# A change to a kernel

A Trainium2 kernel in Tile. Each change is traced through the code before it is run; then its result is given, and at the end why.

## The inputs

From the reference program:

~~~python
kernel_name = 'mk_conv_attn_hybrid_d2_conv_nchw256_b1f00c'
~~~

The reference program's inputs, by name, type and shape:

~~~text
x: float32 [4, 256, 64, 64]
L0_conv_w_in: float32 [256, 256]
L0_conv_w_out: float32 [256, 256]
L0_conv_w_gate: float32 [256, 256]
L0_conv_b_gate: float32 [256]
L0_conv_ln_g: float32 [256]
L0_conv_ln_b: float32 [256]
L0_conv_m_in_w: float32 [1024, 256]
L0_conv_m_conv_w: float32 [512, 4]
L0_conv_m_conv_b: float32 [512]
L0_conv_m_xproj_w: float32 [48, 512]
L0_conv_m_dt_w: float32 [512, 16]
L0_conv_m_dt_b: float32 [512]
L0_conv_m_Alog: float32 [512, 16]
L0_conv_m_D: float32 [512]
L0_conv_m_out_w: float32 [256, 512]
L1_attn_W_in: float32 [1160, 256]
L1_attn_conv_w: float32 [640, 4]
L1_attn_conv_b: float32 [640]
L1_attn_dt_bias: float32 [8]
L1_attn_A_log: float32 [8]
L1_attn_Dp: float32 [8]
L1_attn_gnorm_w: float32 [512]
L1_attn_norm_w: float32 [256]
L1_attn_W_out: float32 [256, 512]
L1_ffn_gate_w: float32 [256, 8]
L1_ffn_gate_b: float32 [8]
L1_ffn_w1: float32 [8, 256, 1024]
L1_ffn_b1: float32 [8, 1024]
L1_ffn_w2: float32 [8, 1024, 256]
L1_ffn_b2: float32 [8, 256]
~~~

## The kernel

This version passes the check below. Parts that the changes do not touch are left out, as marked.

~~~python
from contextlib import ExitStack
import concourse.bass as bass
import concourse.tile as tile
from concourse import mybir
from concourse.masks import make_identity
from concourse._compat import with_exitstack
F32 = mybir.dt.float32
U32 = mybir.dt.uint32
AF = mybir.ActivationFunctionType
ALU = mybir.AluOpType
AX = mybir.AxisListType
PSUM = bass.MemoryType.PSUM
DRAM = bass.MemoryType.DRAM
P = 128
T = 256
Q = 128
NS = T // Q
C = 256
DI = 512
KC = C // P
KD = DI // P
NST = 16
SQ = 4
R = P // SQ
NG = DI // R
DTR = 16
NH = 8
HD = 64
N2 = 64
TAPS = 4
DTK = 32
# ... lines 32 to 34 left out
ROW = C + 1
@with_exitstack
def tile_conv_attn_hybrid(ctx: ExitStack, tc: tile.TileContext, a: dict, out: bass.AP, cap: int, st: int):
    nc = tc.nc
    mm = nc.tensor.matmul
    act = nc.scalar.activation
    tt = nc.vector.tensor_tensor
    ts = nc.vector.tensor_scalar
    x = a["x"]
    NB, _, L = x.shape
    NCH = L // T
# ... lines 46 to 48 left out
    def nm(s):
        return f"{s}_{next(names)}"
    const = ctx.enter_context(tc.tile_pool(name="const", bufs=1))
# ... lines 52 to 55 left out
    ident = const.tile([P, P], F32, name="ident")
# ... lines 57 to 62 left out
    one_c = column(1.0)
    eps5_c = column(1e-5)
    EPS = 1.1920928955078125e-07
    epsb_c = column(EPS * 1e-5)
    def mixers(es):
        wp = es.enter_context(tc.tile_pool(name="weights", bufs=1))
        dram2 = es.enter_context(tc.tile_pool(name="dram2", bufs=3, space=DRAM))
        wk = es.enter_context(tc.tile_pool(name="work", bufs=1))
        pw = es.enter_context(tc.tile_pool(name="pw", bufs=1, space=PSUM))
        pu = es.enter_context(tc.tile_pool(name="pu", bufs=1, space=PSUM))
        py_p = es.enter_context(tc.tile_pool(name="py", bufs=1, space=PSUM))
# ... lines 74 to 78 left out
        def work(shape, tag, bufs=1):
            return wk.tile(shape, F32, name=nm(tag), tag=tag, bufs=bufs)
        def bank_a():
            return pw.tile([P, 512], F32, name=nm("bank_a"), tag="a", bufs=2)
        def bank_b():
            return pw.tile([P, 512], F32, name=nm("bank_b"), tag="b", bufs=1)
        def bank_c():
            return pw.tile([P, 512], F32, name=nm("bank_c"), tag="c", bufs=2)
# ... lines 87 to 99 left out
        m_cb = load("m_conv_b")
# ... lines 101 to 103 left out
        neg_a0 = load("m_Alog")
# ... lines 105 to 109 left out
        s_in = load("W_in", nc.scalar)
        s_cw = load("conv_w", nc.scalar)
        s_cb = load("conv_b", nc.scalar)
# ... lines 113 to 132 left out
        mean_c = filled(1.0 / C, [P, P], "mean_c")
        mean_d = filled(1.0 / DI, [P, P], "mean_d")
        ones = filled(1.0, [P, P], "ones")
# ... lines 136 to 142 left out
        before = mask("before", -1, -1, 1)
        after = mask("after", -1, 1, -1)
        def diagonal(scales, name):
            rows, n = scales.shape
# ... lines 147 to 150 left out
        diag_d0 = diagonal(m_d, "diag_d0")
        diag_d1 = diagonal(s_d, "diag_d1")
        diag_bc = diagonal(s_cwbc, "diag_bc")
        sum4 = wp.tile([P, R], F32, name="sum4", tag="sum4")
# ... lines 155 to 162 left out
        taps_m = taps(m_cw, "taps_m")
        taps_x = taps(s_cw, "taps_x")
# ... lines 165 to 199 left out
        nc.scalar.copy(m_inb, pt_s[:, : 2 * KD])
        for k in range(KC):
            ts(m_in[:, k], m_in[:, k], ln_g[:, k : k + 1], None, ALU.mult)
        g_cen = g_w
        pt_s = bank_a()
        for k in range(KC):
            mm(pt_s[:, :NE], mean_c, g_w[:, k], start=k == 0, stop=k == KC - 1)
        for k in range(KC):
            tt(g_cen[:, k], g_w[:, k], pt_s[:, :NE], ALU.subtract)
# ... lines 209 to 222 left out
                nc.scalar.dma_start(
                    buf_d[r : r + P * k, :].rearrange("(p k) w -> p (k w)", p=P), zeros[:, : k * ROW]
                )
            nc.scalar.dma_start(ans_d[NSLOT : NSLOT + 1, :], zeros[0:1, :C])
        SETS = "natural_log_exp_and_others"
# ... lines 228 to 235 stand in the diff
        def mean_square(src, mean, sq, bank):
            nk = sq.shape[1]
            act(sq, src, AF.Square)
            pv = bank()
            for k in range(nk):
                mm(pv[:, :T], mean, sq[:, k], start=k == 0, stop=k == nk - 1)
            return pv[:, :T]
        def centred(src, tag, bank):
            pm = bank()
            for k in range(KC):
                mm(pm[:, :T], mean_c, src[:, k], start=k == 0, stop=k == KC - 1)
            xc = work([P, KC, T], f"xc{tag}")
            tt(xc, src, pm[:, None, :T].to_broadcast([P, KC, T]), ALU.subtract)
            return xc, mean_square(xc, mean_c, work([P, KC, T], "sq", 2), bank)
        def over_channels(t):
            return t[:, None, :].to_broadcast([P, KC, T])
        def halo(raw, tag, first):
            if first:
                nc.gpsimd.memset(raw[:, :, : TAPS - 1], 0.0)
            else:
                nc.gpsimd.tensor_copy(raw[:, :, : TAPS - 1], carry[tag])
        def keep(raw, tag):
            tail = work([raw.shape[0], raw.shape[1], TAPS - 1], f"tail_{tag}", 2)
            nc.gpsimd.tensor_copy(tail, raw[:, :, T:])
            carry[tag] = tail
        def spread_rows(d):
# ... lines 262 to 268 stand in the diff
            for k in range(TAPS):
                nc.sync.dma_start(
                    t[k * R : (k + 1) * R], d[j * SQ : (j + 1) * SQ, :, k : k + T].rearrange("g c l -> c g l")
                )
            return t
        def convolve(raw4, weights, j, dst, bias, bank):
            pi = bank()[:, :T]
            for i in range(SQ):
                mm(pi[i * R : (i + 1) * R], weights[:, j * SQ + i], raw4[:, i], start=True, stop=True)
            act(dst, pi, AF.Identity, bias=bias[:, j : j + 1])
        def scratch(shape, tag):
# ... lines 280 to 309 stand in the diff
                    for m in range(2):
                        j = mp * 2 + m
# ... lines 312 to 388 stand in the diff
                for q in range(SQ):
# ... lines 390 to 507 stand in the diff
                    mm(po[:, m], w_res[:, k, m * P : (m + 1) * P], xin[:, k], start=k == 0, stop=False)
                for k in range(KC):
# ... lines 510 to 542 stand in the diff
                    o = DI + (mp * 2 + m) * P
# ... lines 544 to 552 stand in the diff
                for k in range(KC):
                    mm(
                        pd[:, s * NH : (s + 1) * NH],
                        xn[:, k, s * Q : (s + 1) * Q],
                        s_in[:, k, o : o + NH],
                        start=k == 0,
                        stop=k == KC - 1,
# ... lines 560 to 625 stand in the diff
                    mm(seg, after, cum[:, i * hh : (i + 1) * hh], start=True, stop=True)
                    act(decay[:, i * hh : (i + 1) * hh], seg.rearrange("p (h l) -> p h l", h=hh), AF.Exp)
                seg = bank_c()
                for g, hs in enumerate(halves):
# ... lines 630 to 647 stand in the diff
                xdt = work([P, NH, HD], "xdt")
                tt(
                    xdt,
                    px.rearrange("p (h d) -> p h d", h=NH),
# ... lines 652 to 658 stand in the diff
                for j in range(KD):
                    mm(po[:, j], diag_d1[:, j], xs[:, j, sl], start=j == 0, stop=False, skip_group_check=True)
                for h in range(NH):
                    mm(half(h), xdt[:, h], decay[:, h], start=False, stop=False, skip_group_check=True)
# ... lines 663 to 671 stand in the diff
                new = work([P, hh, HD], "state", 2)
# ... lines 673 to 686 stand in the diff
                    mm(po[:, m], s_out[:, k, m * P : (m + 1) * P], sz[:, k], start=k == 0, stop=k == KD - 1)
            t2 = work([P, KC, T], "t2")
# ... lines 689 to 695 stand in the diff
                    nc.tensor.transpose(pr[:, s, k * P : (k + 1) * P], t2[:, k, s * Q : (s + 1) * Q], ident)
            pl = bank_c()
            for s in range(NS):
                for k in range(KC):
                    mm(
                        pl[:, s * NE : (s + 1) * NE],
                        t2[:, k, s * Q : (s + 1) * Q],
                        g_cen[:, k],
                        start=k == 0,
                        stop=k == KC - 1,
                    )
            stats = work([P, NS, nc.vector.BN_STATS_DIM], "stats", 2)
            mv = work([P, NS, nc.vector.BN_AGGR_DIM], "mv", 2)
# ... lines 709 to 723 stand in the diff
                return t[:, :, None].to_broadcast([P, NS, NE])
            def along(t):
                return t[:, None].to_broadcast([P, NS, NE])
            ex = small("ex")
            tt(ex, pl[:, : NS * NE].rearrange("p (s e) -> p s e", s=NS), rstd.to_broadcast([P, NS, NE]), ALU.mult)
            tt(ex, ex, along(g_b), ALU.add)
            r = work([P, 6, NS], "red", 2)
            top, den, best, pos, slot, kept = (r[:, i] for i in range(6))
# ... lines 732 to 738 stand in the diff
            nc.vector.tensor_reduce(top, ex, AX.X, ALU.max)
            nc.vector.tensor_copy(row[:, :, C], top)
            hot = small("hot")
            tt(hot, ex, per(top), ALU.is_equal)
# ... lines 743 to 749 stand in the diff
                mm(o, before, hot[:, s], start=True, stop=False)
# ... lines 751 to 759 stand in the diff
            nc.vector.tensor_reduce(slot, hot, AX.X, ALU.add)
            ts(kept, pos, float(cap), None, ALU.is_lt)
            tt(slot, slot, pos, ALU.add)
            ts(slot, slot, float(-NSLOT), None, ALU.add)
            tt(slot, slot, kept, ALU.mult)
# ... lines 765 to 770 stand in the diff
                    out_offset=bass.IndirectOffsetOnAxis(ap=dest_all[:, i0 + s : i0 + s + 1], axis=0),
                    in_=row[:, s],
                    in_offset=None,
# ... lines 774 to 822 stand in the diff
        pt_p = es.enter_context(tc.tile_pool(name="pt", bufs=2, space=PSUM))
        ph_p = es.enter_context(tc.tile_pool(name="ph", bufs=4, space=PSUM))
        po_p = es.enter_context(tc.tile_pool(name="po", bufs=2, space=PSUM))
        cp = es.enter_context(tc.tile_pool(name="expert_const", bufs=1))
        one_row = cp.tile([1, P], F32, name="one_row")
# ... lines 828 to 831 left out
        for e in range(NE):
            w1 = wp.tile([P, KC, FF], F32, name=nm("w1"), tag="w1")
            nc.sync.dma_start(w1, a["w1"][e].rearrange("(k p) f -> p k f", p=P))
            w2 = wp.tile([P, KF, C], F32, name=nm("w2"), tag="w2")
            nc.sync.dma_start(w2, a["w2"][e].rearrange("(k p) d -> p k d", p=P))
            b1 = wp.tile([P, KF], F32, name=nm("b1"), tag="b1")
            nc.sync.dma_start(b1, a["b1"][e])
            b2 = wp.tile([1, C], F32, name=nm("b2"), tag="b2")
            nc.sync.dma_start(b2, a["b2"][e : e + 1])
            for r in range(e * cap, (e + 1) * cap, st):
                rows = wk.tile([P, nj, ROW], F32, name=nm("rows"), tag="rows", bufs=3)
                nc.sync.dma_start(rows, buf_d[r : r + st].rearrange("(j p) w -> p j w", p=P))
                xt = wk.tile([P, KC, st], F32, name=nm("xt"), tag="xt")
                for k in range(KC):
                    pt = pt_p.tile([P, st], F32, name=nm("pt"), tag="pt")
                    for j in range(nj):
                        nc.tensor.transpose(pt[:, j * P : (j + 1) * P], rows[:, j, k * P : (k + 1) * P], ident)
                    nc.vector.tensor_copy(xt[:, k], pt)
                hid = wk.tile([P, KF, st], F32, name=nm("hid"), tag="hid")
# ... lines 851 to 871 left out
                nc.vector.copy_predicated(fixed, ok, zero[:, None].to_broadcast([P, nj, C]))
                nc.scalar.dma_start(ans_d[r : r + st].rearrange("(j p) d -> p j d", p=P), fixed)
    def combine(es):
        wk = es.enter_context(tc.tile_pool(name="out_work", bufs=3))
        pt_p = es.enter_context(tc.tile_pool(name="out_ps", bufs=6, space=PSUM))
        W = 512
        nj = W // P
        for b in range(NB):
            for c in range(L // W):
                sl = slice(c * W, (c + 1) * W)
                t2 = wk.tile([P, KC, W], F32, name=nm("t2o"), tag="t2o")
                nc.sync.dma_start(t2, t2_d[b].rearrange("(k p) l -> p k l", p=P)[:, :, sl])
                rows = wk.tile([P, nj, C], F32, name=nm("ansrows"), tag="ansrows")
                for j in range(nj):
                    i = (b * L + c * W) // P + j
                    nc.gpsimd.indirect_dma_start(
                        out=rows[:, j],
# ... lines 889 to 892 left out
                for k in range(KC):
                    pt = pt_p.tile([P, W], F32, name=nm("pto"), tag="pto")
                    for j in range(nj):
                        nc.tensor.transpose(pt[:, j * P : (j + 1) * P], rows[:, j, k * P : (k + 1) * P], ident)
                    tt(t2[:, k], t2[:, k], pt, ALU.add)
# ... lines 898 to 903 stand in the diff
    def blocks(w):
        w = np.asarray(w)
        return w.reshape(-1, P, w.shape[1]).transpose(1, 0, 2)
    def cols(v):
        return np.asarray(v).reshape(-1, P).T
    def wide(w):
        pad = np.zeros((w.shape[0], DTK - DTR), w.dtype)
        return np.concatenate([w[:, :DTR], pad, w[:, DTR:]], axis=1)
    def by_tap(w):
        return np.asarray(w).reshape(NG, R, TAPS).transpose(2, 1, 0).reshape(P, NG)
# ... lines 914 to 916 left out
    at = {k[8:]: np.asarray(v) for k, v in i.items() if k.startswith("L1_attn_")}
# ... lines 918 to 955 left out
def kernel(**inputs):
# ... lines 957 to 960 left out
    nb, _, hh, ww = inputs["x"].shape
# ... lines 962 to 974 left out
~~~

## The check

Each version is built for the chip and then run in the instruction-level simulator with its race detector on. The run must end, and the outputs must be finite and agree with the reference within bounds. A version can fail by a data race, a semaphore race, a deadlock, NaN or inf, wrong values, a read of memory that it has not written, or a refusal by the build. The simulator fills memory that was never written with NaN and refuses most reads of bytes that still belong to an earlier tile. Tile gives a tile its slot at its first write; tiles of one tag take their slots in the order in which the code first writes them, while other ready work may be reordered; a deadlock over slots is found when the kernel is built. The race detector takes semaphore waits and drains, with what follows from them, as order. Queue order serves between TensorE's matmuls and transposes, except in the row-tile case below; on another engine it does not order a compute instruction's write after an earlier compute instruction's read, whatever the distance. It also counts as data races, when nothing orders them, two engines on one PSUM bank and 32-partition quadrant, reads included; two matmuls from different row tiles of one tiling mode into one bank and quadrant; and two Pool instructions in which different Q7 cores both read or both write the same 16 partitions, the cores being counted from each operand's start partition. A wait on an engine's compute instruction covers its earlier compute instructions. Most reads of SBUF or PSUM bytes last written under another tensor's name are refused, padding included.

## Change 1, to the kernel above

~~~diff
--- before.py
+++ after.py
@@ -228,8 +228,8 @@
         nc.scalar.preload_act_table_set(SETS)
         def silus(*tiles):
             for t in tiles:
-                tc.keep_in_program_order(act(t, t, AF.Silu))
-            return tc.keep_in_program_order(nc.scalar.preload_act_table_set(SETS))
+                act(t, t, AF.Silu)
+            nc.scalar.preload_act_table_set(SETS)
         def inv_sqrt(dst, src, eps, scale=1.0):
             act(dst, src, AF.Ln, bias=eps, scale=scale)
             act(dst, dst, AF.Exp, scale=-0.5)
@@ -262,7 +262,7 @@
             return d.rearrange("(j g) c l -> (g c) j l", j=KD)
         def to_taps(raw, tag):
             d = scratch([NG, R, TAPS - 1 + T], tag)
-            nc.sync.dma_start(spread_rows(d), raw)
+            nc.scalar.dma_start(spread_rows(d), raw)
             return d
         def tapped(d, j):
             t = work([P, SQ, T], "raw4", 3)
@@ -280,30 +280,38 @@
             return dram2.tile(shape, F32, name=nm(tag), tag=tag)
         carry = {}
         class Chunk:
-            pass
-        def front0(k_):
+            def __init__(self, b, c):
+                self.b, self.c = b, c
+                self.dt4, self.u4, self.gx, self.bc4, self.e0 = {}, {}, {}, {}, {}
+                self.da, self.h, self.p = {}, {}, {}
+        def front0(k_, at):
             first = k_.c == 0
             xin = load_x(k_, "xin")
-            yield
+            yield at + 1
             pc = two(bank_a())
             for m in range(KC):
                 for k in range(KC):
                     mm(pc[:, m], w_cen[:, k, m * P : (m + 1) * P], xin[:, k], start=k == 0, stop=k == KC - 1)
-            pv = mean_square(pc, mean_c, work([P, KC, T], "sq", 2), bank_a)
-            yield
-            rstd = work([P, T], "rstd", 3)
-            inv_sqrt(rstd, pv, eps5_c)
-            t = work([P, KC, T], "t")
-            tt(t, pc, over_channels(rstd), ALU.mult)
-            yield
+            sq = work([P, KC, T], "sq", 2)
+            act(sq, pc, AF.Square)
             k_.pre0 = pre0 = work([P, KC + 2 * KD, T], "pre0")
             pg = two(bank_a())
             for m in range(KC):
                 for k in range(KC):
                     mm(pg[:, m], w_gate[:, k, m * P : (m + 1) * P], xin[:, k], start=k == 0, stop=k == KC - 1)
+            for m in range(KC):
                 act(pre0[:, m], pg[:, m], AF.Identity, bias=b_gate[:, m : m + 1])
+            yield at + 2
+            pv = bank_a()
+            for k in range(KC):
+                mm(pv[:, :T], mean_c, sq[:, k], start=k == 0, stop=k == KC - 1)
+            rstd = work([P, T], "rstd", 3)
+            inv_sqrt(rstd, pv[:, :T], eps5_c)
+            t = work([P, KC, T], "t")
+            tt(t, pc, over_channels(rstd), ALU.mult)
             raw = work([P, KD, TAPS - 1 + T], "raw")
             halo(raw, "raw0", first)
+            yield at + 3
             for half in range(2):
                 for mp in range(2):
                     pi = two(bank_a())
@@ -312,77 +320,81 @@
                         o = half * KD + j
                         for k in range(KC):
                             mm(pi[:, m], m_in[:, k, o * P : (o + 1) * P], t[:, k], start=k == 0, stop=k == KC - 1)
+                    for m in range(2):
+                        j = mp * 2 + m
+                        o = half * KD + j
                         dst = raw[:, j, TAPS - 1 :] if half == 0 else pre0[:, KC + j]
                         act(dst, pi[:, m], AF.Identity, bias=m_inb[:, o : o + 1])
-                    yield
                 if half == 0:
                     keep(raw, "raw0")
                     d = to_taps(raw, "raw0_d")
-            parts = [tapped(d, 0)]
-            for j in range(KD):
-                if j + 1 < KD:
-                    parts.append(tapped(d, j + 1))
-                yield
+                    yield at + 4
+            yield at + 5
+            parts = [tapped(d, j) for j in range(2)]
+            yield at + 7
+            for j in range(2):
                 convolve(parts[j], taps_m, j, pre0[:, KC + KD + j], m_cb, bank_a)
-            yield
-        def mid0(k_, loaded):
+                parts.append(tapped(d, 2 + j))
+            yield at + 8
+            for j in range(2, KD):
+                convolve(parts[j], taps_m, j, pre0[:, KC + KD + j], m_cb, bank_a)
+        def mid0(k_):
             pre0 = k_.pre0
             xs = pre0[:, KC + KD :]
+            silus(pre0)
             k_.gx_d = scratch([2 * KD, P, T], "gx_d")
-            nc.sync.dma_start(k_.gx_d.rearrange("k p l -> p k l"), pre0[:, KC:])
+            nc.scalar.dma_start(k_.gx_d.rearrange("k p l -> p k l"), pre0[:, KC:])
+            yield 1
             rows = DTK + 2 * NST
             pd = bank_a()
             for k in range(KD):
                 mm(pd[:rows, :T], m_xp[:, k], xs[:, k], start=k == 0, stop=k == KD - 1)
+            z = pre0[:, :KC]
+            act(z, z, AF.Exp, scale=-1.0)
             dbl = work([rows, T], "dbl")
             act(dbl, pd[:rows, :T], AF.Identity, bias=dt_one)
             k_.bc_d = scratch([2, NST, T], "bc_d")
-            nc.sync.dma_start(k_.bc_d.rearrange("s n l -> (s n) l"), dbl[DTK:rows])
-            yield
+            nc.scalar.dma_start(k_.bc_d.rearrange("s n l -> (s n) l"), dbl[DTK:rows])
+            act(z, z, AF.Ln, bias=one_c)
+            act(z, z, AF.Exp, scale=-1.0)
+            k_.z_d = scratch([KC, P, T], "z_d")
+            nc.scalar.dma_start(k_.z_d.rearrange("k p l -> p k l"), z)
+            yield 2
             e = work([P, KD, T], "mid", 3)
             w = work([P, KD, T], "mid", 3)
             dt = work([P, KD, T], "mid", 3)
+            pps = []
             for mp in range(2):
                 pp = two(bank_a())
                 for m in range(2):
                     j = mp * 2 + m
                     mm(pp[:, m], m_dtw[:, j * P : (j + 1) * P], dbl[: DTR + 1], start=True, stop=True)
-                act(e[:, mp * 2 : mp * 2 + 2], pp, AF.Abs)
-                act(dt[:, mp * 2 : mp * 2 + 2], pp, AF.Relu)
+                pps.append(pp)
+            for mp in range(2):
+                act(e[:, mp * 2 : mp * 2 + 2], pps[mp], AF.Abs)
+                act(dt[:, mp * 2 : mp * 2 + 2], pps[mp], AF.Relu)
+            yield 3
             act(e, e, AF.Exp, scale=-1.0)
-            yield
-            z = pre0[:, :KC]
-            with tc.issue_after(loaded.ins):
-                act(z, z, AF.Exp, scale=-1.0)
-            act(z, z, AF.Ln, bias=one_c)
-            act(z, z, AF.Exp, scale=-1.0)
-            k_.z_d = scratch([KC, P, T], "z_d")
-            nc.sync.dma_start(k_.z_d.rearrange("k p l -> p k l"), z)
             act(w, e, AF.Identity, bias=one_c)
+            yield 4
             nc.vector.scalar_tensor_tensor(e, w, -1.0, e, ALU.add, ALU.subtract)
-            yield
+            yield 5
             act(w, w, AF.Ln)
             tt(dt, dt, e, ALU.subtract)
-            yield
+            yield 6
             tt(dt, dt, w, ALU.add)
             k_.dt_d = scratch([NG, R, T], "dt_d")
             nc.sync.dma_start(spread_rows(k_.dt_d), dt)
-            yield
+            yield 7
             tt(w, dt, xs, ALU.mult)
             k_.u_d = scratch([NG, R, T], "u_d")
             nc.sync.dma_start(spread_rows(k_.u_d), w)
-            yield
         da_bufs = []
         for i in range(2):
             t = wp.tile([P, SQ, T], F32, name=f"da{i}", tag=f"da{i}")
             nc.gpsimd.memset(t[:, :, 0:1], 0.0)
             da_bufs.append(t)
         turn = iter(range(10**9))
-        owed = []
-        def pay(ins=None):
-            for f in owed:
-                f(ins)
-            owed.clear()
         def load_j(k_, j):
             for name, src in (("dt4", k_.dt_d), ("u4", k_.u_d)):
                 t = work([P, SQ, T], name, 2)
@@ -390,118 +402,130 @@
                     nc.sync.dma_start(
                         t[q * R : (q + 1) * R], src[j * SQ : (j + 1) * SQ].rearrange("g c l -> c g l")
                     )
-                setattr(k_, name, {**getattr(k_, name, {}), j: t})
+                getattr(k_, name)[j] = t
+        def load_gx(k_, j):
+            k_.gx[j] = work([P, 2, T], "gx", 2)
+            nc.sync.dma_start(k_.gx[j], k_.gx_d.rearrange("(s j) p l -> j p s l", s=2)[j])
         def load_bc(k_, f):
-            t = work([P, 2, T], "bc4", SQ)
+            t = work([P, 2, T], "bc4", SQ + 1)
             for q in range(SQ):
                 for s in range(2):
                     nc.sync.dma_start(
                         t[q * R : (q + 1) * R, s], k_.bc_d[s, f * SQ + q, :].partition_broadcast(R)
                     )
-            return t
+            k_.bc4[f] = t
         def joins(k_, j):
-            e0 = work([P, SQ, SQ], "e0", 2)
+            if k_.c == 0:
+                return
+            k_.e0[j] = e0 = work([P, SQ, SQ], "e0", 2)
             sl = slice(j * SQ, (j + 1) * SQ)
             nc.gpsimd.tensor_tensor(
                 e0, neg_a0[:, sl], k_.dt4[j][:, :, 0:1].to_broadcast([P, SQ, SQ]), ALU.mult
             )
             act(e0, e0, AF.Exp)
-            nc.gpsimd.tensor_tensor(e0, e0, carry["h"][:, sl], ALU.mult)
-            return e0
-        def scan0(k_, after_it):
-            first = k_.c == 0
-            hlast = work([P, NG, SQ], "hlast", 2)
-            bcs = {}
-            e0 = None
-            def decays(u):
+            nc.gpsimd.tensor_tensor(e0, e0, k_.prev.hlast[:, sl], ALU.mult)
+        def decays(k_, u):
+            j, f = divmod(u, SQ)
+            k_.da[u] = da = da_bufs[next(turn) % len(da_bufs)]
+            for q in range(SQ):
+                act(da[:, q, 1:], k_.dt4[j][:, q, 1:], AF.Exp, scale=neg_a0[:, j * SQ + q, f : f + 1])
+        owed, weighed = [], []
+        def weigh(k_, u, beside):
+            j, f = divmod(u, SQ)
+            k_.p[u] = ps = []
+            for i in range(0, SQ, 2):
+                p = work([P, 2, T], "p", 4)
+                op = nc.gpsimd.tensor_tensor(
+                    p, k_.h[u][:, i : i + 2], k_.bc4[f][:, 1, None, :].to_broadcast([P, 2, T]), ALU.mult
+                )
+                ps += [p[:, 0], p[:, 1]]
+                if beside is not None and i == 0:
+                    tc.add_manual_dep(
+                        op.ins,
+                        beside.ins.name,
+                        mybir.DependencyInfo(mybir.DependencyClass.Sync, mybir.DependencyReason.DATA),
+                        reason="beside the next scan",
+                    )
+        def add_up(k_, u):
+            j, f = divmod(u, SQ)
+            if f == 0 and j % 2 == 0:
+                k_.py = py_p.tile([P, 2, T], F32, name=nm("py"), tag="py")
+            py = k_.py
+            if f == 0:
+                mm(py[:, j % 2], diag_d0[:, j], k_.gx[j][:, 1], start=True, stop=False, skip_group_check=True)
+            for i in range(SQ):
+                mm(
+                    py[i * R : (i + 1) * R, j % 2],
+                    sum4,
+                    k_.p[u][i],
+                    start=False,
+                    stop=f == SQ - 1 and i == SQ - 1,
+                    skip_group_check=True,
+                )
+            if f == SQ - 1:
+                if j == 0:
+                    k_.g = work([P, KD, T], "g0")
+                def gate():
+                    tt(k_.g[:, j], k_.gx[j][:, 0], py[:, j % 2], ALU.mult)
+                return gate
+        def unit(k_, u, nxt):
+            j, f = divmod(u, SQ)
+            if u == 0:
+                k_.hlast = work([P, NG, SQ], "hlast", 2)
+            bc = k_.bc4[f]
+            ub = pu.tile([P, SQ, T], F32, name=nm("ub"), tag="ub")
+            last = tt(ub, k_.u4[j], bc[:, 0, None, :].to_broadcast([P, SQ, T]), ALU.mult)
+            if k_.c:
+                last = tt(ub[:, :, 0], ub[:, :, 0], k_.e0[j][:, :, f], ALU.add)
+            gate = settle(last)
+            if u + 1 < NST:
+                decays(k_, u + 1)
+            elif nxt:
+                decays(nxt, 0)
+            k_.h[u] = h = work([P, SQ, T], "h", 3)
+            nc.vector.tensor_tensor_scan(
+                h.rearrange("p g l -> p (g l)"),
+                k_.da.pop(u).rearrange("p g l -> p (g l)"),
+                ub.rearrange("p g l -> p (g l)"),
+                0.0,
+                ALU.mult,
+                ALU.add,
+            )
+            owed.append((k_, u))
+            if gate:
+                gate()
+            who, jn = (k_, j + 1) if j + 1 < KD else (nxt, 0)
+            if who:
+                if f == 1:
+                    load_j(who, jn)
+                if f == 2:
+                    load_gx(who, jn)
+                if f == 3:
+                    joins(who, jn)
+            if j == KD - 1 and nxt:
+                load_bc(nxt, f)
+        def settle(beside=None):
+            gate = None
+            if weighed:
+                gate = add_up(*weighed.pop())
+            if owed:
+                k_, u = owed.pop()
                 j, f = divmod(u, SQ)
-                da = da_bufs[next(turn) % len(da_bufs)]
-                for q in range(SQ):
-                    act(
-                        da[:, q, 1:], k_.dt4[j][:, q, 1:], AF.Exp,
-                        scale=neg_a0[:, j * SQ + q, f : f + 1],
-                    )
-                return da
-            da_next = k_.da if hasattr(k_, "da") else decays(0)
-            for u in range(NST):
-                j, f = divmod(u, SQ)
-                if f == 0:
-                    if j == 0:
-                        bcs = k_.bcs4
-                    gx = work([P, 2, T], "gx", 2)
-                    nc.sync.dma_start(gx, k_.gx_d.rearrange("(s j) p l -> j p s l", s=2)[j])
-                    if not first:
-                        e0 = joins(k_, j)
-                da = da_next
-                bc = bcs[f]
-                ub = pu.tile([P, SQ, T], F32, name=nm("ub"), tag="ub")
-                last = tt(ub, k_.u4[j], bc[:, 0, None, :].to_broadcast([P, SQ, T]), ALU.mult)
-                if not first:
-                    last = tt(ub[:, :, 0], ub[:, :, 0], e0[:, :, f], ALU.add)
-                pay(last)
-                h = work([P, SQ, T], "h", 3)
-                nc.vector.tensor_tensor_scan(
-                    h.rearrange("p g l -> p (g l)"),
-                    da.rearrange("p g l -> p (g l)"),
-                    ub.rearrange("p g l -> p (g l)"),
-                    0.0,
-                    ALU.mult,
-                    ALU.add,
-                )
-                nc.scalar.copy(hlast[:, j * SQ : (j + 1) * SQ, f], h[:, :, T - 1])
-                if u + 1 < NST:
-                    if f == SQ - 2 and j + 1 < KD:
-                        load_j(k_, j + 1)
-                    da_next = decays(u + 1)
-                if j == KD - 1 and after_it:
-                    if f == 0:
-                        after_it.bcs4 = {}
-                    after_it.bcs4[f] = load_bc(after_it, f)
-                    if f == SQ - 2:
-                        load_j(after_it, 0)
-                def weigh(ins, h=h, bc=bc, f=f, j=j, gx=gx):
-                    ps = []
-                    for i in range(0, SQ, 2):
-                        p = work([P, 2, T], "p", 4)
-                        ps += [p[:, 0], p[:, 1]]
-                        op = nc.gpsimd.tensor_tensor(
-                            p, h[:, i : i + 2], bc[:, 1, None, :].to_broadcast([P, 2, T]), ALU.mult
-                        )
-                        if ins is not None and i == 0:
-                            tc.add_manual_dep(
-                                op.ins,
-                                ins.ins.name,
-                                mybir.DependencyInfo(mybir.DependencyClass.Sync, mybir.DependencyReason.DATA),
-                                reason="beside the next scan",
-                            )
-                    if f == 0 and j % 2 == 0:
-                        k_.py = py_p.tile([P, 2, T], F32, name=nm("py"), tag="py")
-                    if f == 0 and j == 0:
-                        k_.g = work([P, KD, T], "g0")
-                    py = k_.py
-                    if f == 0:
-                        mm(py[:, j % 2], diag_d0[:, j], gx[:, 1], start=True, stop=False, skip_group_check=True)
-                    for i in range(SQ):
-                        mm(
-                            py[i * R : (i + 1) * R, j % 2], sum4, ps[i],
-                            start=False, stop=f == SQ - 1 and i == SQ - 1, skip_group_check=True,
-                        )
-                    if f == SQ - 1:
-                        tt(k_.g[:, j], gx[:, 0], py[:, j % 2], ALU.mult)
-                owed.append(weigh)
-                yield
-            carry["h"] = hlast
+                nc.scalar.copy(k_.hlast[:, j * SQ : (j + 1) * SQ, f], k_.h[u][:, :, T - 1])
+                weigh(k_, u, beside)
+                weighed.append((k_, u))
+            return gate
         def tail0(k_):
             xin = load_x(k_, "xtail")
             z = work([P, KC, T], "z")
             nc.sync.dma_start(z, k_.z_d.rearrange("k p l -> p k l"))
-            yield
+            yield 2
             po = two(bank_b())
             for m in range(KC):
                 for k in range(KD):
                     mm(po[:, m], m_out[:, k, m * P : (m + 1) * P], k_.g[:, k], start=k == 0, stop=k == KD - 1)
             tt(z, z, po, ALU.mult)
-            yield
+            yield 3
             po = two(bank_b())
             for m in range(KC):
                 for k in range(KC):
@@ -510,33 +534,37 @@
                     mm(po[:, m], w_out[:, k, m * P : (m + 1) * P], z[:, k], start=False, stop=k == KC - 1)
             k_.x1 = x1 = z
             nc.scalar.copy(x1, po)
-            yield
+            yield 4
         def front1(k_):
             first = k_.c == 0
             x1 = k_.x1
-            xc, pv = centred(x1, "1", bank_b)
-            yield
+            pm = bank_b()
+            for k in range(KC):
+                mm(pm[:, :T], mean_c, x1[:, k], start=k == 0, stop=k == KC - 1)
+            xc = work([P, KC, T], "xc1")
+            tt(xc, x1, pm[:, None, :T].to_broadcast([P, KC, T]), ALU.subtract)
+            sq = work([P, KC, T], "sq", 2)
+            act(sq, xc, AF.Square)
+            yield 5
+            pv = bank_b()
+            for k in range(KC):
+                mm(pv[:, :T], mean_c, sq[:, k], start=k == 0, stop=k == KC - 1)
+            rboth = work([P, T], "rstd", 3)
             rstd = work([P, T], "rstd", 3)
-            inv_sqrt(rstd, pv, eps5_c)
-            rboth = work([P, T], "rstd", 3)
-            inv_sqrt(rboth, pv, epsb_c, scale=1.0 + EPS)
-            xn = work([P, KC, T], "xn")
+            act(rboth, pv[:, :T], AF.Ln, bias=epsb_c, scale=1.0 + EPS)
+            act(rstd, pv[:, :T], AF.Ln, bias=eps5_c)
+            act(rboth, rboth, AF.Exp, scale=-0.5)
+            act(rstd, rstd, AF.Exp, scale=-0.5)
+            xn = work([P, KC, T], "t")
             tt(xn, xc, over_channels(rboth), ALU.mult)
             k_.res = res = work([P, KC, T], "res1", 2)
             tt(res, xc, over_channels(rstd), ALU.mult)
             tt(res, res, x1, ALU.add)
-            yield
             raw = work([P, KD, TAPS - 1 + T], "raw")
             rbc = work([P, 1, TAPS - 1 + T], "rbc")
             halo(raw, "raw1", first)
             halo(rbc, "rbc", first)
-            k_.pre1 = pre1 = work([P, 2 * KD, T], "pre1")
-            pi = bank_b()[:, :T]
-            o = 2 * DI
-            for k in range(KC):
-                mm(pi, s_in[:, k, o : o + P], xn[:, k], start=k == 0, stop=k == KC - 1)
-            nc.scalar.copy(rbc[:, 0, TAPS - 1 :], pi)
-            keep(rbc, "rbc")
+            yield 6
             for mp in range(2):
                 pi = two(bank_b())
                 for m in range(2):
@@ -544,9 +572,15 @@
                     for k in range(KC):
                         mm(pi[:, m], s_in[:, k, o : o + P], xn[:, k], start=k == 0, stop=k == KC - 1)
                 nc.scalar.copy(raw[:, mp * 2 : mp * 2 + 2, TAPS - 1 :], pi)
-                yield
             keep(raw, "raw1")
             d = to_taps(raw, "raw1_d")
+            yield 7
+            pi = bank_b()[:, :T]
+            o = 2 * DI
+            for k in range(KC):
+                mm(pi, s_in[:, k, o : o + P], xn[:, k], start=k == 0, stop=k == KC - 1)
+            nc.scalar.copy(rbc[:, 0, TAPS - 1 :], pi)
+            keep(rbc, "rbc")
             o = 2 * DI + 2 * N2
             pd = bank_b()
             for s in range(NS):
@@ -560,66 +594,67 @@
                     )
             v = work([P, NS, NH], "dv", 2)
             tt(v, pd[:, : NS * NH].rearrange("p (s h) -> p s h", s=NS), s_dtb[:, None].to_broadcast([P, NS, NH]), ALU.add)
-            yield
-            for mp in range(2):
+            k_.pre1 = pre1 = work([P, 2 * KD, T], "pre1")
+            parts = [tapped(d, 0)]
+            def project(mp):
                 pi = two(bank_b())
                 for m in range(2):
                     o = (mp * 2 + m) * P
                     for k in range(KC):
                         mm(pi[:, m], s_in[:, k, o : o + P], xn[:, k], start=k == 0, stop=k == KC - 1)
                 nc.scalar.copy(pre1[:, mp * 2 : mp * 2 + 2], pi)
-            yield
-            k_.dt1 = dt = work([P, NS, NH], "dt1", 2)
+            yield 8
+            project(0)
             e = work([P, NS, NH], "de", 2)
             w = work([P, NS, NH], "dw", 2)
             act(e, v, AF.Abs)
             act(e, e, AF.Exp, scale=-1.0)
             act(w, e, AF.Identity, bias=one_c)
+            nc.vector.scalar_tensor_tensor(e, w, -1.0, e, ALU.add, ALU.subtract)
             k_.bcs = bcs = work([P, T], "bcs")
             pi = bank_b()[:, :T]
             for k in range(TAPS):
                 mm(pi, diag_bc[:, k], rbc[:, 0, k : k + T], start=k == 0, stop=k == TAPS - 1)
             act(bcs, pi, AF.Identity, bias=s_cbbc)
-            yield
-            nc.vector.scalar_tensor_tensor(e, w, -1.0, e, ALU.add, ALU.subtract)
+            yield 9
             act(w, w, AF.Ln)
-            parts = [tapped(d, 0)]
-            for j in range(KD):
-                if j + 1 < KD:
-                    parts.append(tapped(d, j + 1))
-                yield
-                convolve(parts[j], taps_x, j, pre1[:, KD + j], s_cb, bank_b)
             tt(w, w, e, ALU.subtract)
+            k_.dt1 = dt = work([P, NS, NH], "dt1", 2)
             nc.vector.scalar_tensor_tensor(dt, v, 0.0, w, ALU.max, ALU.add)
             k_.da1 = da = work([P, NS, NH], "da1", 2)
             tt(da, dt, neg_a1[:, None].to_broadcast([P, NS, NH]), ALU.mult)
-            yield
-        def ssd(k_):
+            project(1)
+            convolve(parts[0], taps_x, 0, pre1[:, KD], s_cb, bank_b)
+            parts.append(tapped(d, 1))
+            yield 10
+            parts.append(tapped(d, 2))
+            convolve(parts[1], taps_x, 1, pre1[:, KD + 1], s_cb, bank_b)
+            yield 11
+            parts.append(tapped(d, 3))
+            convolve(parts[2], taps_x, 2, pre1[:, KD + 2], s_cb, bank_b)
+            yield 12
+            convolve(parts[3], taps_x, 3, pre1[:, KD + 3], s_cb, bank_b)
+            silus(pre1, bcs)
+            yield 13
+        hh = NH // 2
+        halves = [slice(g * N2, (g + 1) * N2) for g in range(2)]
+        def ssd(k_, at):
             sz = k_.pre1[:, :KD]
             xs = k_.pre1[:, KD:]
             bcs, dt, da = k_.bcs, k_.dt1, k_.da1
-            hh = NH // 2
             cc = work([P, T], "cc")
             for g in range(2):
-                nc.sync.dma_start(cc[g * N2 : (g + 1) * N2], bcs[N2:])
-            halves = [slice(g * N2, (g + 1) * N2) for g in range(2)]
+                nc.scalar.dma_start(cc[g * N2 : (g + 1) * N2], bcs[N2:])
             if k_.c == 0:
                 state = work([P, hh, HD], "state", 2)
                 nc.gpsimd.memset(state, 0.0)
                 carry["state"] = state
-            for s in range(NS):
-                sl = slice(s * Q, (s + 1) * Q)
-                state = carry["state"]
+            def masked(s):
                 cum = work([P, NH, Q], "cum")
                 for h in range(NH):
                     act(cum[:, h], upto, AF.Copy, scale=da[:, s, h : h + 1])
-                pe = bank_c()
-                mm(pe[:, :NH], after, da[:, s], start=True, stop=True)
-                for g, hs in enumerate(halves):
-                    mm(pe[hs, NH : NH + hh], ones[:, :N2], da[:, s, g::2], start=True, stop=True)
-                dend = work([P, NH + hh], "dend", 2)
-                act(dend, pe[:, : NH + hh], AF.Exp)
-                yield
+                return cum
+            def sums(s, cum):
                 decay = work([P, NH, Q], "decay")
                 for i in range(2):
                     seg = bank_c()
@@ -630,18 +665,21 @@
                     mm(seg[hs], ones[:, :N2], cum[:, g::2], start=True, stop=True)
                 cdec = work([P, hh, Q], "cdec")
                 act(cdec, seg.rearrange("p (h l) -> p h l", h=hh), AF.Exp)
-                yield
-                tt(cdec, cdec, cc[:, None, sl].to_broadcast([P, hh, Q]), ALU.mult)
+                pe = bank_c()
+                mm(pe[:, :NH], after, da[:, s], start=True, stop=True)
+                for g, hs in enumerate(halves):
+                    mm(pe[hs, NH : NH + hh], ones[:, :N2], da[:, s, g::2], start=True, stop=True)
+                dend = work([P, NH + hh], "dend", 2)
+                act(dend, pe[:, : NH + hh], AF.Exp)
+                return decay, cdec, dend
+            def pairs(s, decay, cdec):
+                sl = slice(s * Q, (s + 1) * Q)
                 pg = bank_c()
                 mm(pg[:, :Q], bcs[:N2, sl], cc[:N2, sl], start=True, stop=True)
                 gm = work([P, Q], "gm")
                 tt(gm, pg[:, :Q], upto, ALU.mult)
                 tt(decay, decay, gm[:, None].to_broadcast([P, NH, Q]), ALU.mult)
-                yield
-                pb = bank_c()
-                nc.tensor.transpose(pb[:, :N2], bcs[:N2, sl], ident[:N2, :N2])
-                bt = work([P, N2], "bt", 2)
-                nc.scalar.copy(bt, pb[:, :N2])
+                tt(cdec, cdec, cc[:, None, sl].to_broadcast([P, hh, Q]), ALU.mult)
                 px = bank_c()
                 for j in range(KD):
                     nc.tensor.transpose(px[:, j * P : (j + 1) * P], xs[:, j, sl], ident)
@@ -652,7 +690,14 @@
                     dt[:, s, :, None].to_broadcast([P, NH, HD]),
                     ALU.mult,
                 )
-                yield
+                pb = bank_c()
+                nc.tensor.transpose(pb[:, :N2], bcs[:N2, sl], ident[:N2, :N2])
+                bt = work([P, N2], "bt", 2)
+                nc.scalar.copy(bt, pb[:, :N2])
+                return xdt, bt
+            def outputs(s, decay, cdec, xdt, dend):
+                sl = slice(s * Q, (s + 1) * Q)
+                state = carry["state"]
                 po = bank_c().rearrange("p (j l) -> p j l", j=KD)
                 def half(h):
                     return po[h % 2 * HD : (h % 2 + 1) * HD, h // 2]
@@ -663,9 +708,10 @@
                 for h in range(NH):
                     hs, q = halves[h % 2], h // 2
                     mm(half(h), state[hs, q], cdec[hs, q], start=False, stop=h == NH - 1, skip_group_check=True)
+                tt(xdt, xdt, dend[:, :NH, None].to_broadcast([P, NH, HD]), ALU.mult)
                 tt(sz[:, :, sl], sz[:, :, sl], po, ALU.mult)
-                yield
-                tt(xdt, xdt, dend[:, :NH, None].to_broadcast([P, NH, HD]), ALU.mult)
+            def behind(s, xdt, bt, dend):
+                state = carry["state"]
                 ph = bank_c()[:, : hh * HD].rearrange("p (h d) -> p h d", h=hh)
                 for g, hs in enumerate(halves):
                     mm(ph[hs], bt, xdt[:, g::2], start=True, stop=True)
@@ -673,14 +719,34 @@
                 tt(new, state, dend[:, NH:, None].to_broadcast([P, hh, HD]), ALU.mult)
                 tt(new, new, ph, ALU.add)
                 carry["state"] = new
-                yield
-        def back1(k_):
+            cum = masked(0)
+            yield at + 1
+            decay, cdec, dend = sums(0, cum)
+            yield at + 2
+            xdt, bt = pairs(0, decay, cdec)
+            yield at + 3
+            outputs(0, decay, cdec, xdt, dend)
+            cum = masked(1)
+            yield at + 4
+            behind(0, xdt, bt, dend)
+            decay, cdec, dend = sums(1, cum)
+            yield at + 5
+            xdt, bt = pairs(1, decay, cdec)
+            yield at + 6
+            outputs(1, decay, cdec, xdt, dend)
+            yield at + 7
+            behind(1, xdt, bt, dend)
+            k_.sq = work([P, KD, T], "cum")
+            act(k_.sq, sz, AF.Square)
+            yield at + 8
+        def back1(k_, at):
             b, c = k_.b, k_.c
             sz = k_.pre1[:, :KD]
-            pm = mean_square(sz, mean_d, work([P, KD, T], "cum"), bank_c)
+            pm = bank_c()
+            for k in range(KD):
+                mm(pm[:, :T], mean_d, k_.sq[:, k], start=k == 0, stop=k == KD - 1)
             rr = work([P, T], "rstd", 3)
-            inv_sqrt(rr, pm, eps5_c)
-            yield
+            inv_sqrt(rr, pm[:, :T], eps5_c)
             po = two(bank_c())
             for m in range(KC):
                 for k in range(KD):
@@ -689,7 +755,7 @@
             tt(t2, po, over_channels(rr), ALU.mult)
             tt(t2, t2, k_.res, ALU.add)
             nc.sync.dma_start(t2_d[b].rearrange("(k p) l -> p k l", p=P)[:, :, c * T : (c + 1) * T], t2)
-            yield
+            yield at + 1
             pr = two(bank_c())
             for s in range(NS):
                 for k in range(KC):
@@ -709,15 +775,14 @@
             for s in range(NS):
                 nc.vector.bn_stats(out=stats[:, s], in_=pr[:, s])
                 nc.vector.bn_aggr(out=mv[:, s], in_=stats[:, s])
-            yield
             rstd = work([P, NS, 1], "rtok", 2)
             inv_sqrt(rstd, mv[:, :, 1:2], eps5_c)
+            yield at + 2
             shift = work([P, NS, 1], "shift", 2)
             nc.vector.scalar_tensor_tensor(shift, mv[:, :, 0:1], -1.0, rstd, ALU.mult, ALU.mult)
             row = work([P, NS, ROW], "row")
             for s in range(NS):
                 act(row[:, s, :C], pr[:, s], AF.Identity, scale=rstd[:, s], bias=shift[:, s])
-            yield
             def small(tag):
                 return work([P, NS, NE], tag, 2)
             def per(t):
@@ -732,7 +797,7 @@
             nc.vector.tensor_reduce(top, ex, AX.X, ALU.max)
             tt(ex, ex, per(top), ALU.subtract)
             act(ex, ex, AF.Exp)
-            yield
+            yield at + 3
             nc.vector.tensor_reduce(den, ex, AX.X, ALU.add)
             nc.vector.reciprocal(den, den)
             tt(ex, ex, per(den), ALU.mult)
@@ -743,7 +808,7 @@
             tt(hot, hot, along(rank), ALU.mult)
             nc.vector.tensor_reduce(best, hot, AX.X, ALU.max)
             tt(hot, hot, per(best), ALU.is_equal)
-            yield
+            yield at + 4
             pp = bank_c()
             for s in range(NS):
                 o = pp[:, s * NE : (s + 1) * NE]
@@ -751,9 +816,9 @@
                 mm(o, ones, seen, start=False, stop=s == 0)
                 for s2 in range(s):
                     mm(o, ones, hot[:, s2], start=False, stop=s2 == s - 1)
+            yield at + 5
             for s in range(NS):
                 tt(seen, seen, hot[:, s], ALU.add)
-            yield
             tt(ex, hot, pp[:, : NS * NE].rearrange("p (s e) -> p s e", s=NS), ALU.mult)
             nc.vector.tensor_reduce(pos, ex, AX.X, ALU.add)
             tt(hot, hot, along(base_slot), ALU.mult)
@@ -765,6 +830,7 @@
             ts(slot, slot, float(NSLOT), None, ALU.add)
             i0 = (b * L + c * T) // P
             nc.vector.tensor_copy(dest_all[:, i0 : i0 + NS], slot)
+            yield at + 6
             for s in range(NS):
                 nc.gpsimd.indirect_dma_start(
                     out=buf_d,
@@ -774,49 +840,62 @@
                     bounds_check=NSLOT - 1,
                     oob_is_err=False,
                 )
-            yield
         def then(*gens):
             for g in gens:
                 yield from g
-        chunks = []
-        for b in range(NB):
-            for c in range(NCH):
-                k_ = Chunk()
-                k_.b, k_.c = b, c
-                chunks.append(k_)
+        chunks = [Chunk(b, c) for b in range(NB) for c in range(NCH)]
         n_chunks = len(chunks)
+        for k_, prev in zip(chunks[1:], chunks):
+            k_.prev = prev
         def at(i):
             return chunks[i] if 0 <= i < n_chunks else None
-        def run(gen):
-            for _ in gen:
-                pass
-        def step(gen, times=1):
-            for _ in range(times):
-                next(gen, None)
-        run(front0(chunks[0]))
+        streams = []
+        def begin(gen, now, slot=0):
+            streams.append([gen, slot, now])
+        def go_on(now):
+            for st_ in list(streams):
+                while st_[2] + st_[1] <= now:
+                    nxt = next(st_[0], None)
+                    if nxt is None:
+                        streams.remove(st_)
+                        break
+                    st_[1] = nxt
+        now = 0
+        begin(front0(chunks[0], 0), now)
+        while streams:
+            go_on(now)
+            now += 1
+        first_turn = now
         for i in range(-1, n_chunks + 2):
-            cur, one, two_, back, back2 = at(i), at(i + 1), at(i + 2), at(i - 1), at(i - 2)
-            pres = ([one.pre0] if one else []) + ([back2.pre1, back2.bcs] if back2 else [])
-            loaded = silus(*pres) if pres else None
-            lead = then(
-                mid0(one, loaded) if one else iter(()), front0(two_) if two_ else iter(())
-            )
-            second = then(tail0(back), front1(back)) if back else iter(())
-            third = then(ssd(back2), back1(back2)) if back2 else iter(())
-            units = scan0(cur, one) if cur else iter(range(NST))
-            if not cur:
-                pay()
-            for u, _ in enumerate(units):
-                step(third, 2 if u % 2 else 1)
-                step(lead)
-                step(second)
-            for g in (third, lead, second):
-                run(g)
+            cur, one, two_, last = at(i), at(i + 1), at(i + 2), at(i - 1)
+            t0 = now
+            if last:
+                begin(then(tail0(last), front1(last), ssd(last, 13), back1(last, 21)), t0)
+            if one:
+                begin(mid0(one), t0)
+            if two_:
+                begin(front0(two_, 7), t0, 7)
+            for u in range(NST):
+                if cur:
+                    unit(cur, u, one)
+                else:
+                    gate = settle()
+                    if gate:
+                        gate()
+                go_on(now)
+                now += 1
+                if i == -1 and u == NST - 4:
+                    for f in range(SQ):
+                        load_bc(chunks[0], f)
+                    load_j(chunks[0], 0)
+                    load_gx(chunks[0], 0)
             if i == -1:
-                chunks[0].bcs4 = {f: load_bc(chunks[0], f) for f in range(SQ)}
-                load_j(chunks[0], 0)
+                decays(chunks[0], 0)
             if i == 0:
                 clear_rows()
+        while streams:
+            go_on(now)
+            now += 1
     def experts(es):
         wp = es.enter_context(tc.tile_pool(name="expert_w", bufs=2))
         wk = es.enter_context(tc.tile_pool(name="expert_work", bufs=2))
@@ -898,6 +977,8 @@
                 nc.scalar.dma_start(out[b].rearrange("(k p) l -> p k l", p=P)[:, :, sl], t2)
     for phase in (mixers, experts, combine):
         with ExitStack() as es:
+            if phase is mixers:
+                es.enter_context(tc.manual_schedule())
             phase(es)
 def layouts(i):
     import numpy as np
~~~

### Trace

**Step 1. Hunks in order.**
- `silus`: drops `keep_in_program_order`; touches the ACT table order.
- `to_taps`: the store moves from SP to ACT.
- `Chunk`/`front0`: numbered yields; `pc`, `pg`, `pv` on tag a (2 banks); tags sq, t, raw, raw4.
- `mid0`: calls `silus(pre0)` itself; several stores go to ACT; `pps` holds two a banks.
- `load_j`, `load_gx`, `load_bc`: tag bc4 goes from 4 to 5 buffers; gx is loaded early.
- - `scan0` becomes `decays`, `weigh`, `add_up`, `unit`, `settle`, and `joins` changes beside it; tags e0, da, p (4), h (3), py, g0, hlast.
- `tail0`/`front1`: bank b; `xn` moves to tag t.
- `ssd`/`back1`: bank c; `k_.sq` on tag cum.
- Driver: streams with slots; `manual_schedule` over the mixers.

**Step 2. The clock.** `go_on` advances a stream when `st_[2] + st_[1] <= now`, oldest stream first, after `unit`. One iteration is 16 slots. For chunk `last`, `tail0` runs at 0, 2, 3; `front1` at 4 to 12; `ssd(last, 13)` at 13 to 20; `back1(last, 21)` at 21 to 27, which are slots 5 to 11 of the next iteration. `mid0` runs at 0 to 7. `front0(two_, 7)` runs at 7, 8, 9, 10, 11, 12, 14, 15. If the manual schedule keeps the written order, a slot freed by lines that stand earlier in that order is there in time; one that only a later instruction on the same engine frees makes the build meet a deadlock. Each shared tag is therefore run by hand.

**Step 3. Tag a, 2 banks.** At slot 8 `front0` writes `pc`, then `pg`, and reads `pg` in `act(pre0[:, m], ...)`. At slot 9 `pv = bank_a()` is a third tile while `pc` still awaits `tt(t, pc, ...)`, which itself needs `pv`. Does `pv` wait on `pc`? `pg` has no reader left by then, so one bank is free. Slots come out of a free pool rather than by fixed rotation, so `pv` takes `pg`'s bank. `mid0` uses this tag only at slots 1 and 2: `pd` is read before `pps`, and both `pps` tiles are read at the end of slot 2. No overlap with slots 8 to 15.

**Step 4. Tag t, now shared.** `xn` is written at slot 5 and last read in `project(1)` at slot 9. `front0` writes `t` at slot 9 too. Which comes first? The `last` stream was begun before `front0`, so `project(1)` precedes `tt(t, pc, ...)`. `t` is read to slot 11, before the next slot 5. Both are `[P, KC, T]`.

**Step 5. raw, raw4, pre0.** `front1` holds raw at slots 5 and 6, `front0` at 9 and 10. raw4 has three buffers: `front1` takes tap 0 at slot 7, tap 1 at 9, tap 2 at 10 and tap 3 at 11, never more than two live, with the last convolve at 12. `front0` then takes two at 12; at 14 `convolve(parts[0])` stands before `tapped(d, 2)`. `pre0` is last read by `tt(w, dt, xs, ...)` at slot 7; the next one is first written at slot 8. All earlier in order.

**Step 6. Scan unit, first trip.** At i = -1, u = 12, `load_bc`, `load_j` and `load_gx` read scratch that `mid0` stored at slots 0, 1, 6 and 7. `decays(chunks[0], 0)` then fills da0. Unit 0: `settle` finds nothing, `decays(1)` fills da1, the scan reads da0. Unit 1 weighs u = 0 and fills da0, whose scan is past. Column 0 of each da was set by `memset(t[:, :, 0:1], 0.0)` and stays untouched.

**Step 7. Middle trip, j = 1.** Unit 5 adds up u = 3, and `gate` multiplies `gx[0]` by `py[:, 0]` after the scan. Unit 6 writes `py[:, 1]` for u = 4, then `load_gx(k_, 2)` takes the buffer of `gx[0]`, whose last reader was that gate. dt4 for j = 2 arrives at unit 5, replacing j = 0, last used by `decays` in unit 2. `joins` at unit 7 writes e0 for j = 2 after unit 7 read e0 of j = 1. A new `py` at unit 10 follows the gate of unit 9.

**Step 8. Last trip and crossing.** Unit 12 loads the next chunk's `bc4[0]` into the fifth buffer. Unit 13 needs one more: its `settle` has just issued `weigh` of u = 12, the last reader of the old `bc4[0]`. Units 14 and 15 follow the same way, and old `bc4[3]` is read at the next unit 0. Does `tail0` see all of `k_.g`? u = 15 is weighed at the next unit 0, added up at unit 1, gated in that unit; `yield 2` delays the matmul to slot 2. `k_.g` of the next chunk is first written at unit 5. `joins` for jn = 3 at unit 11 reads `k_.prev.hlast[:, 12:16]`, completed at unit 0. A first chunk of a batch returns early and `if k_.c` skips e0. When `cur` is None, `settle()` still pays and the gate is called.

**Step 9. Banks b and c.** Bank b is written and evacuated within each step: for example slot 7 copies `pi` to `rbc` before `pd` is taken, and slot 5 has both Ln reads of `pv`. Bank c: `ssd` ends at 20, `back1` at slot 11 of the next iteration, and the next `ssd` starts at 13. `pr` and `pl` live together to step 23; `pp` comes at 25. No third holder.

**Step 10. Other tags of the long chain.** `pre1` is rewritten at slot 8; old `sz` is last read by `back1`'s `po` matmuls at slot 5, and `bcs` at slot 2. cum: slots 13, 16 and 20, with readers at 14, 17 and 21, and 1024 elements each. `decay`, `cdec` and `xdt` are read by `outputs(0)` and `behind(0)` before `sums(1)` and `pairs(1)` rewrite them. `row` is scattered at slot 27 and rewritten at 39. `z_d` is written in iteration c-1 and read in c+1. `clear_rows` is written at the end of i = 0; the first scatter comes in i = 2.

**Step 11. Values, operands, space.** `silus(pre1, bcs)` at slot 12 follows both projections and all four convolves; `silus(pre0)` follows slot 15. Every Silu is followed by the preload, and ACT is FIFO. `ub` plus `e0` and the gate each take one PSUM input; Pool operands are all SBUF. bc4 gains 2 KiB per partition and the dropped xn tag returns 2 KiB. PSUM stays at 2+1+2+2+1 = 8 banks. Stores on ACT are plain HWDGE copies, legal there. Names such as `hh` and `halves` are bound before use.

**Step 12. Hidden parts.** `load_x`, `two` and the weight set-up are left out; nothing in the printed lines makes them fail in written order.

**Step 13. Forecast.** No printed tile needs a slot whose last reader comes later. The riskiest access is `pv` on tag a with `pc` live; it closes because `act(pre0[:, m], pg[:, m], ...)` has already released `pg`. Next is `xn` on tag t, closed by the stream order at slot 9. A pass is expected; the remaining risk is a slot deadlock in the unseen set-up under the manual schedule.

Verdict before the run: it passes the check (chance of passing: 77 in 100).

### Result

The version passed the check. It also gave the right result on a Trainium2 chip.

## Why change 1 passed

A near version read memory that it had not written, or went out of bounds:

~~~text
RuntimeError: Attempt to read data for sbuf tensor g0_13387_59339 (id: 8601) accessed memory that's potentially conflicting with
  - g0_13207_58537 (line 80, id: 8480)
~~~

From that version to this one:

~~~diff
--- before.py
+++ after.py
@@ -430,5 +430,5 @@
             for q in range(SQ):
                 act(da[:, q, 1:], k_.dt4[j][:, q, 1:], AF.Exp, scale=neg_a0[:, j * SQ + q, f : f + 1])
-        owed = []
+        owed, weighed = [], []
         def weigh(k_, u, beside):
             j, f = divmod(u, SQ)
@@ -507,11 +507,12 @@
         def settle(beside=None):
             gate = None
-            if len(owed) > 1:
-                gate = add_up(*owed.pop(0))
+            if weighed:
+                gate = add_up(*weighed.pop())
             if owed:
-                k_, u = owed[-1]
+                k_, u = owed.pop()
                 j, f = divmod(u, SQ)
                 nc.scalar.copy(k_.hlast[:, j * SQ : (j + 1) * SQ, f], k_.h[u][:, :, T - 1])
                 weigh(k_, u, beside)
+                weighed.append((k_, u))
             return gate
         def tail0(k_):
~~~

The place most open to a break is the drain after the last chunk. `k_.g[:, 3]` is written only by the gate that `add_up` returns for u = 15, and `tail0` reads `k_.g[:, k]` for k = 0 to 3 at slot 2.

With `weighed`, when `cur` is None, slot 0 adds up u = 14 and weighs u = 15 (`weighed.append((k_, u))`). Slot 1 reaches `gate = add_up(*weighed.pop())`, and the driver calls `gate()`. The fourth column is therefore written before slot 2.

The near version waits for `len(owed) > 1`. While units run this gives the same schedule, because each unit appends. In the drain nothing is appended: slot 0 pops u = 14 and leaves only u = 15, so from slot 1 on `add_up` is never reached and u = 15 is merely weighed again. Column 3 of the last chunk's g0 is never written. Tag `g0` has one buffer, so those bytes still belong to the previous chunk's g0, as the message's two g0 names show. The reading instruction is not named; likely it is `tail0`'s `m_out` matmul.

The deciding rule, from the message and the stated check, is that most reads of SBUF or PSUM bytes last written under another tensor's name are refused, as this read of `g0` was.

The trace in hindsight. The forecast was right. Step 8 decided it: "u = 15 is weighed at the next unit 0, added up at unit 1, gated in that unit", with "When `cur` is None, `settle()` still pays and the gate is called". That is the place where the near version broke. Step 13 ranked `pv` on tag a as riskiest and did not name the drain. Step 2 rested on `manual_schedule` keeping the written order, and step 12 on left-out lines; the pass settles the doubt about a slot deadlock for this build.

To carry over. When a software pipeline defers work in a list, run its drain by hand: check that the last entry still meets the condition that releases it once nothing more is appended, and before the consumer's slot.
